# A change to a kernel

A Trainium2 kernel in raw Bass. Each change is traced through the code before it is run; then its result is given, and at the end why.

## The inputs

From the reference program:

~~~python
kernel_name = 'mk_dlrm_tower_d1_rec_r8_d43d44'
~~~

The reference program's inputs, by name, type and shape:

~~~text
r_bottom_output: float32 [512, 128]
ids: int32 [512, 26]
tbl_0: float32 [12500, 128]
tbl_1: float32 [125000, 128]
tbl_2: float32 [1000, 128]
tbl_3: float32 [1250, 128]
tbl_4: float32 [12500, 128]
tbl_5: float32 [12500, 128]
tbl_6: float32 [1000, 128]
tbl_7: float32 [1000, 128]
tbl_8: float32 [1000, 128]
tbl_9: float32 [1250, 128]
tbl_10: float32 [1250, 128]
tbl_11: float32 [12500, 128]
tbl_12: float32 [12500, 128]
tbl_13: float32 [1000, 128]
tbl_14: float32 [12500, 128]
tbl_15: float32 [1250, 128]
tbl_16: float32 [12500, 128]
tbl_17: float32 [12500, 128]
tbl_18: float32 [12500, 128]
tbl_19: float32 [1000, 128]
tbl_20: float32 [1000, 128]
tbl_21: float32 [1000, 128]
tbl_22: float32 [1000, 128]
tbl_23: float32 [1000, 128]
tbl_24: float32 [1000, 128]
tbl_25: float32 [1000, 128]
W_top1: float32 [479, 512]
b_top1: float32 [512]
W_top2: float32 [512, 256]
b_top2: float32 [256]
W_top3: float32 [256, 1]
~~~

## The kernel

This version passes the check below.

~~~python
from contextlib import ExitStack
import concourse.bass as bass
from concourse import mybir
F32 = mybir.dt.float32
I32 = mybir.dt.int32
ALU = mybir.AluOpType
ACT = mybir.ActivationFunctionType
P = 128
B = 512
D = 128
NTAB = 26
NF = NTAB + 1
TILES = B // P
SLOT = 32
QUADS = (NF + 3) // 4
PACK = P // SLOT
HALF = 64
NMM = HALF // PACK
PAIR_COLS = NF - 1
KG = (PAIR_COLS + 3) // 4
H1, H2 = 512, 256
N1, N2 = H1 // P, H2 // P
def quad_slots(q):
    return range(4 * q, min(4 * q + 4, NF))
def build(nc, bottom, ids, tables, w1_pairs, w1_bottom, b1, w2, b2, w3, out):
    ctx = ExitStack()
    with ctx:
        def sb(name, shape, dt=F32):
            return ctx.enter_context(nc.sbuf_tensor(name, shape, dt))
        def ps(name, shape, dt=F32):
            return ctx.enter_context(nc.psum_tensor(name, shape, dt))
        def sem(name):
            return ctx.enter_context(nc.semaphore(name))
        idx = sb("idx", [P, TILES, NTAB], I32)
        emb = sb("emb", [P, TILES, NF, D])
        embT = sb("embT", [P, B, SLOT])
        pairs = sb("pairs", [P, KG, B])
        w1p = sb("w1p", [P, KG, H1])
        w1b = sb("w1b", [P, H1])
        w2s = sb("w2s", [P, N1, H2])
        w3s = sb("w3s", [P, N2])
        b1s = sb("b1s", [P, N1])
        b2s = sb("b2s", [P, N2])
        h1 = sb("h1", [P, TILES, N1, P])
        h2 = sb("h2", [P, TILES, N2, P])
        y = sb("y", [1, B])
        ident = sb("ident", [P, P])
        tr_ps = ps("tr_ps", [P, 2, 4, P])
        gram_ps = ps("gram_ps", [P, NMM, P])
        h1_ps = ps("h1_ps", [P, N1, P])
        h2_ps = ps("h2_ps", [P, 4, P])
        s_idx = sem("s_idx")
        s_bottom = sem("s_bottom")
        s_w1 = sem("s_w1")
        s_w2 = sem("s_w2")
        s_gather = [[sem(f"s_gather_{t}_{q}") for q in range(QUADS)] for t in range(TILES)]
        s_ident0 = sem("s_ident0")
        s_ident = sem("s_ident")
        s_pad = sem("s_pad")
        s_tr = sem("s_tr")
        s_trD = sem("s_trD")
        s_trA = sem("s_trA")
        s_gram = sem("s_gram")
        s_pairD = sem("s_pairD")
        s_pairA = sem("s_pairA")
        s_h1mm = sem("s_h1mm")
        s_h1 = sem("s_h1")
        s_h2mm = sem("s_h2mm")
        s_h2 = sem("s_h2")
        s_ymm = sem("s_ymm")
        s_y = sem("s_y")
        s_out = sem("s_out")
        block = ctx.enter_context(nc.Block())
        @block.sync
        def _(sp):
            sp.dma_start(idx[:], ids.rearrange("(t p) f -> p t f", p=P)).then_inc(s_idx, 16)
            sp.dma_start(emb[:, :, 0, :], bottom.rearrange("(t p) d -> p t d", p=P)).then_inc(s_bottom, 16)
            sp.dma_start(w1p[:], w1_pairs).then_inc(s_w1, 16)
            sp.dma_start(w1b[:], w1_bottom).then_inc(s_w1, 16)
            sp.dma_start(b1s[:], b1).then_inc(s_w1, 16)
            sp.dma_start(w2s[:], w2.rearrange("(k p) n -> p k n", p=P)).then_inc(s_w2, 16)
            sp.dma_start(b2s[:], b2).then_inc(s_w2, 16)
            sp.dma_start(w3s[:], w3).then_inc(s_w2, 16)
            sp.wait_ge(s_y, TILES)
            sp.dma_start(out.rearrange("b o -> o b"), y[:]).then_inc(s_out, 16)
            sp.wait_ge(s_out, 16)
        @block.gpsimd
        def _(pool):
            nc.gpsimd.memset(ident[:], 0.0).then_inc(s_ident0, 1)
            pool.wait_ge(s_ident0, 1)
            nc.gpsimd.affine_select(out=ident[:], in_=ident[:], compare_op=ALU.not_equal, fill=1.0, base=0,
                                    pattern=[[-1, P]], channel_multiplier=1).then_inc(s_ident, 1)
            pool.wait_ge(s_idx, 16)
            for t in range(TILES):
                for q in range(QUADS):
                    for slot in quad_slots(q):
                        if slot:
                            f = slot - 1
                            pool.indirect_dma_start(
                                emb[:, t, slot, :], None, tables[f],
                                bass.IndirectOffsetOnAxis(ap=idx[:, t, f:f + 1], axis=0),
                            ).then_inc(s_gather[t][q], 16)
        def quad_number(t, q):
            return t * QUADS + q
        def wait_embT(eng, t, q):
            n = quad_number(t, q)
            eng.wait_ge(s_trD, n // 2 + 1)
            if n:
                eng.wait_ge(s_trA, (n + 1) // 2)
        @block.tensor
        def _(pe):
            def transposes(t, q):
                n = quad_number(t, q)
                if n >= 2:
                    pe.wait_ge(s_trA if n % 2 else s_trD, n // 2)
                if q == 0 and t == 0:
                    pe.wait_ge(s_bottom, 16)
                pe.wait_ge(s_gather[t][q], 16 * sum(1 for s in quad_slots(q) if s))
                for k, slot in enumerate(quad_slots(q)):
                    last = nc.tensor.transpose(tr_ps[:, n % 2, k, :], emb[:, t, slot, :], ident[:])
                last.then_inc(s_tr, 1)
            def gram(t, h):
                g = 2 * t + h
                if h == 0:
                    wait_embT(pe, t, QUADS - 1)
                if g:
                    pe.wait_ge(s_pairD, g)
                    pe.wait_ge(s_pairA, g)
                for m in range(NMM):
                    b0 = t * P + h * HALF + m * PACK
                    last = nc.tensor.matmul(gram_ps[:, m, 0:PACK * PAIR_COLS],
                                            embT[:, b0:b0 + PACK, :].rearrange("p b s -> p (b s)"),
                                            embT[:, b0:b0 + PACK, 1:NF], start=True, stop=True)
                last.then_inc(s_gram, 1)
            def layer1(t):
                pe.wait_ge(s_pairD, 2 * t + 2)
                pe.wait_ge(s_pairA, 2 * t + 2)
                if t:
                    pe.wait_ge(s_h1, N1 * t)
                bs = slice(t * P, (t + 1) * P)
                for n in range(N1):
                    ns = slice(n * P, (n + 1) * P)
                    nc.tensor.matmul(h1_ps[:, n, :], w1b[:, ns], embT[:, bs, 0], start=True, stop=False)
                    for g in range(KG):
                        rows = min(4, PAIR_COLS - 4 * g) * SLOT
                        last = nc.tensor.matmul(h1_ps[:, n, :], w1p[0:rows, g, ns], pairs[0:rows, g, bs],
                                                start=False, stop=(g == KG - 1))
                last.then_inc(s_h1mm, 1)
            def layer2(t):
                pe.wait_ge(s_h1, N1 * (t + 1))
                if t:
                    pe.wait_ge(s_h2, N2 * t)
                    pe.wait_ge(s_y, t)
                for n in range(N2):
                    for k in range(N1):
                        last = nc.tensor.matmul(h2_ps[:, n, :], w2s[:, k, n * P:(n + 1) * P], h1[:, t, k, :],
                                                start=(k == 0), stop=(k == N1 - 1))
                last.then_inc(s_h2mm, 1)
            def layer3(t):
                pe.wait_ge(s_h2, N2 * (t + 1))
                for k in range(N2):
                    last = nc.tensor.matmul(h2_ps[0:1, 2, :], w3s[:, k:k + 1], h2[:, t, k, :],
                                            start=(k == 0), stop=(k == N2 - 1))
                last.then_inc(s_ymm, 1)
            pe.wait_ge(s_ident, 1)
            for t in range(TILES + 1):
                for q in range(QUADS):
                    if t:
                        if q == 0:
                            if t == 1:
                                pe.wait_ge(s_pad, 1)
                            gram(t - 1, 0)
                        if q == 1:
                            gram(t - 1, 1)
                        if q == 2:
                            if t == 1:
                                pe.wait_ge(s_w1, 48)
                            layer1(t - 1)
                        if q == 3:
                            if t == 1:
                                pe.wait_ge(s_w2, 48)
                            layer2(t - 1)
                        if q == 4:
                            layer3(t - 1)
                    if t < TILES:
                        transposes(t, q)
        def move_quad(copy, t, q, done):
            n = quad_number(t, q)
            w = len(quad_slots(q))
            copy(embT[:, t * P:(t + 1) * P, 4 * q:4 * q + w].rearrange("p b s -> p s b"),
                 tr_ps[:, n % 2, 0:w, :]).then_inc(done, 1)
        def move_pairs(copy, t, h, samples, done):
            b0 = t * P + h * HALF
            for s in samples:
                for jj in range(4):
                    gs = len(range(jj, PAIR_COLS, 4))
                    src = gram_ps[s * SLOT:(s + 1) * SLOT, :, s * PAIR_COLS + jj:(s + 1) * PAIR_COLS:4]
                    dst = pairs[jj * SLOT:(jj + 1) * SLOT, 0:gs, b0 + s:b0 + HALF:PACK]
                    last = copy(dst.rearrange("p g m -> p m g"), src)
            last.then_inc(done, 1)
        @block.vector
        def _(dve):
            nc.vector.memset(embT[:, :, NF:SLOT], 0.0).then_inc(s_pad, 1)
            for t in range(TILES + 1):
                for q in range(QUADS):
                    if t and q < 2:
                        dve.wait_ge(s_gram, 2 * (t - 1) + q + 1)
                        move_pairs(nc.vector.tensor_copy, t - 1, q, (0, 1), s_pairD)
                    if t < TILES and quad_number(t, q) % 2 == 0:
                        dve.wait_ge(s_tr, quad_number(t, q) + 1)
                        move_quad(nc.vector.tensor_copy, t, q, s_trD)
        @block.scalar
        def _(act):
            for t in range(TILES + 1):
                for q in range(QUADS):
                    if t and q < 2:
                        act.wait_ge(s_gram, 2 * (t - 1) + q + 1)
                        move_pairs(nc.scalar.copy, t - 1, q, (2, 3), s_pairA)
                    if t and q == 2:
                        act.wait_ge(s_h1mm, t)
                        for n in range(N1):
                            nc.scalar.activation(h1[:, t - 1, n, :], h1_ps[:, n, :], ACT.Relu,
                                                 bias=b1s[:, n:n + 1]).then_inc(s_h1, 1)
                    if t and q == 3:
                        act.wait_ge(s_h2mm, t)
                        for n in range(N2):
                            nc.scalar.activation(h2[:, t - 1, n, :], h2_ps[:, n, :], ACT.Relu,
                                                 bias=b2s[:, n:n + 1]).then_inc(s_h2, 1)
                    if t and q == 4:
                        act.wait_ge(s_ymm, t)
                        nc.scalar.copy(y[:, (t - 1) * P:t * P], h2_ps[0:1, 2, :]).then_inc(s_y, 1)
                    if t < TILES and quad_number(t, q) % 2 == 1:
                        act.wait_ge(s_tr, quad_number(t, q) + 1)
                        move_quad(nc.scalar.copy, t, q, s_trA)
def kernel(**inputs):
    import numpy as np
    import concourse.bacc as bacc
    from concourse.bass_utils import run_bass_kernel_spmd
    npairs = NF * (NF - 1) // 2
    w1 = np.asarray(inputs["W_top1"])
    i, j = np.triu_indices(NF, k=1)
    w1_pairs = np.zeros((P, KG, H1), w1.dtype)
    w1_pairs[SLOT * ((j - 1) % 4) + i, (j - 1) // 4] = w1[:npairs]
    laid = {
        "bottom": inputs["r_bottom_output"],
        "ids": inputs["ids"],
        "w1_pairs": w1_pairs,
        "w1_bottom": w1[npairs:],
        "b1": np.asarray(inputs["b_top1"]).reshape(N1, P).T,
        "w2": inputs["W_top2"],
        "b2": np.asarray(inputs["b_top2"]).reshape(N2, P).T,
        "w3": np.asarray(inputs["W_top3"]).reshape(N2, P).T,
    }
    for f in range(NTAB):
        laid[f"tbl_{f}"] = inputs[f"tbl_{f}"]
    nc = bacc.Bacc("TRN2", target_bir_lowering=False, num_devices=1)
    arrays, aps = {}, {}
    for name, a in laid.items():
        a = np.ascontiguousarray(a)
        arrays[f"in_{name}"] = a
        aps[name] = nc.dram_tensor(f"in_{name}", a.shape, mybir.dt.from_np(a.dtype), kind="ExternalInput").ap()
    out = nc.dram_tensor("out_y", (B, 1), F32, kind="ExternalOutput").ap()
    build(nc, aps["bottom"], aps["ids"], [aps[f"tbl_{f}"] for f in range(NTAB)], aps["w1_pairs"], aps["w1_bottom"],
          aps["b1"], aps["w2"], aps["b2"], aps["w3"], out)
    r = run_bass_kernel_spmd(nc, [arrays], core_ids=[0])
    return r.results[0]["out_y"]
~~~

## The check

Each version is built for the chip and then run in the instruction-level simulator with its race detector on. The run must end, and the outputs must be finite and agree with the reference within bounds. A version can fail by a data race, a semaphore race, a deadlock, NaN or inf, wrong values, a read of memory that it has not written, or a refusal by the build. The simulator fills memory that was never written with NaN and refuses most reads of bytes that still belong to an earlier tile.

## Change 1, to the kernel above

~~~diff
--- before.py
+++ after.py
@@ -2,27 +2,70 @@
 import concourse.bass as bass
 from concourse import mybir
 F32 = mybir.dt.float32
+F32R = mybir.dt.float32r
 I32 = mybir.dt.int32
 ALU = mybir.AluOpType
 ACT = mybir.ActivationFunctionType
 P = 128
 B = 512
 D = 128
-NTAB = 26
+TILES = B // P
+LAST = TILES - 1
+VOCAB = [12500, 125000, 1000, 1250, 12500, 12500, 1000, 1000, 1000, 1250, 1250, 12500, 12500, 1000, 12500, 1250, 12500,
+         12500, 12500, 1000, 1000, 1000, 1000, 1000, 1000, 1000]
+NTAB = len(VOCAB)
 NF = NTAB + 1
-TILES = B // P
+PAIRS = NF * (NF - 1) // 2
+CHUNKS = 8
+TROWS = 1000
+TP = TROWS // CHUNKS
+ONEHOT = 6
+ONEHOT_TABLES = [f for f in range(NTAB) if VOCAB[f] == TROWS][:ONEHOT]
+GATHER_TABLES = [f for f in range(NTAB) if f not in ONEHOT_TABLES]
+SLOT_TABLE = [None] + ONEHOT_TABLES + GATHER_TABLES
+GATHERED = len(GATHER_TABLES)
+FIRST_GATHERED = 1 + ONEHOT
+QUADS = (GATHERED + 3) // 4
 SLOT = 32
-QUADS = (NF + 3) // 4
 PACK = P // SLOT
 HALF = 64
 NMM = HALF // PACK
-PAIR_COLS = NF - 1
-KG = (PAIR_COLS + 3) // 4
+COLS = NF - 1
+KG = (COLS + 3) // 4
 H1, H2 = 512, 256
 N1, N2 = H1 // P, H2 // P
+LATE_QUADS = 1
+EARLY_COLS = FIRST_GATHERED + 4 * (QUADS - LATE_QUADS) - 1
+LATE_COLS = COLS - EARLY_COLS
+EARLY_KG = EARLY_COLS // 4
 def quad_slots(q):
-    return range(4 * q, min(4 * q + 4, NF))
-def build(nc, bottom, ids, tables, w1_pairs, w1_bottom, b1, w2, b2, w3, out):
+    first = FIRST_GATHERED + 4 * q
+    return range(first, min(first + 4, NF))
+def plan():
+    steps = [("bottom", 0, 0)]
+    for i in range(max(ONEHOT, QUADS)):
+        if i < ONEHOT:
+            steps.append(("onehot", 0, i))
+        if i < QUADS:
+            steps.append(("quad", 0, i))
+    for t in range(1, TILES):
+        prev = [("gram", t - 1, 0), ("gram", t - 1, 1), ("layer1", t - 1, 0), ("layer2", t - 1, 0), ("layer3", t - 1, 0)]
+        for q in range(QUADS):
+            if t == LAST and q == QUADS - 1:
+                steps += prev
+                prev = []
+                steps.append(("gram", LAST, 0))
+            elif prev:
+                steps.append(prev.pop(0))
+            steps.append(("quad", t, q))
+        steps += prev
+    return steps + [("gram", LAST, 1), ("late_gram", LAST, 0), ("early_layer1", LAST, 0), ("late_layer1", LAST, 0),
+                    ("late_layer2", LAST, 0), ("late_layer3", LAST, 0)]
+STEPS = plan()
+TURNS = [s for s in STEPS if s[0] in ("bottom", "onehot", "quad", "late_gram")]
+def turn(step, t, i):
+    return TURNS.index((step, t, i))
+def build(nc, bottom, ids, ids_onehot, tables, w1_pairs, w1_bottom, b1, w2, b2, w3, out):
     ctx = ExitStack()
     with ctx:
         def sb(name, shape, dt=F32):
@@ -32,7 +75,14 @@
         def sem(name):
             return ctx.enter_context(nc.semaphore(name))
         idx = sb("idx", [P, TILES, NTAB], I32)
-        emb = sb("emb", [P, TILES, NF, D])
+        idb = sb("idb", [TP, ONEHOT, B], I32)
+        rowid = sb("rowid", [TP, CHUNKS])
+        raw = sb("raw", [TP, 2, CHUNKS, D])
+        hi = sb("hi", [TP, 2, CHUNKS, D], F32R)
+        lo = sb("lo", [TP, 2, CHUNKS, D], F32R)
+        pick = sb("pick", [TP, CHUNKS, B], F32R)
+        bot = sb("bot", [P, TILES, D])
+        emb = sb("emb", [P, 2, GATHERED, D])
         embT = sb("embT", [P, B, SLOT])
         pairs = sb("pairs", [P, KG, B])
         w1p = sb("w1p", [P, KG, H1])
@@ -41,25 +91,32 @@
         w3s = sb("w3s", [P, N2])
         b1s = sb("b1s", [P, N1])
         b2s = sb("b2s", [P, N2])
-        h1 = sb("h1", [P, TILES, N1, P])
-        h2 = sb("h2", [P, TILES, N2, P])
+        h1 = sb("h1", [P, 2, N1, P])
+        h2 = sb("h2", [P, 2, N2, P])
         y = sb("y", [1, B])
         ident = sb("ident", [P, P])
-        tr_ps = ps("tr_ps", [P, 2, 4, P])
+        turn_ps = ps("turn_ps", [P, 2, 4, P])
         gram_ps = ps("gram_ps", [P, NMM, P])
         h1_ps = ps("h1_ps", [P, N1, P])
         h2_ps = ps("h2_ps", [P, 4, P])
         s_idx = sem("s_idx")
+        s_idb = sem("s_idb")
         s_bottom = sem("s_bottom")
+        s_raw = [sem(f"s_raw_{b}") for b in range(2)]
         s_w1 = sem("s_w1")
         s_w2 = sem("s_w2")
         s_gather = [[sem(f"s_gather_{t}_{q}") for q in range(QUADS)] for t in range(TILES)]
         s_ident0 = sem("s_ident0")
         s_ident = sem("s_ident")
+        s_rowid = sem("s_rowid")
         s_pad = sem("s_pad")
-        s_tr = sem("s_tr")
-        s_trD = sem("s_trD")
-        s_trA = sem("s_trA")
+        s_hi = sem("s_hi")
+        s_lo = sem("s_lo")
+        s_pick = sem("s_pick")
+        s_picked = sem("s_picked")
+        s_turn = sem("s_turn")
+        s_turnD = sem("s_turnD")
+        s_turnA = sem("s_turnA")
         s_gram = sem("s_gram")
         s_pairD = sem("s_pairD")
         s_pairA = sem("s_pairA")
@@ -69,13 +126,31 @@
         s_h2 = sem("s_h2")
         s_ymm = sem("s_ymm")
         s_y = sem("s_y")
+        s_last1mm = sem("s_last1mm")
+        s_last1D = sem("s_last1D")
+        s_last1A = sem("s_last1A")
+        s_last2mm = sem("s_last2mm")
+        s_last2D = sem("s_last2D")
+        s_last2A = sem("s_last2A")
         s_out = sem("s_out")
         block = ctx.enter_context(nc.Block())
+        def load_table(eng, k):
+            f = ONEHOT_TABLES[k]
+            src = tables[f].rearrange("(p c) d -> p c d", c=CHUNKS)
+            whole = TP // 16 * 16
+            eng.dma_start(raw[0:whole, k % 2], src[0:whole]).then_inc(s_raw[k % 2], 16)
+            eng.dma_start(raw[whole:TP, k % 2], src[whole:TP]).then_inc(s_raw[k % 2], 16)
         @block.sync
         def _(sp):
             sp.dma_start(idx[:], ids.rearrange("(t p) f -> p t f", p=P)).then_inc(s_idx, 16)
-            sp.dma_start(emb[:, :, 0, :], bottom.rearrange("(t p) d -> p t d", p=P)).then_inc(s_bottom, 16)
-            sp.dma_start(w1p[:], w1_pairs).then_inc(s_w1, 16)
+            load_table(sp, 0)
+            sp.dma_start(bot[:], bottom.rearrange("(t p) d -> p t d", p=P)).then_inc(s_bottom, 16)
+            load_table(sp, 1)
+            for k in range(2, ONEHOT):
+                sp.wait_ge(s_lo, k - 1)
+                load_table(sp, k)
+                if k == 3:
+                    sp.dma_start(w1p[:], w1_pairs).then_inc(s_w1, 16)
             sp.dma_start(w1b[:], w1_bottom).then_inc(s_w1, 16)
             sp.dma_start(b1s[:], b1).then_inc(s_w1, 16)
             sp.dma_start(w2s[:], w2.rearrange("(k p) n -> p k n", p=P)).then_inc(s_w2, 16)
@@ -87,165 +162,313 @@
         @block.gpsimd
         def _(pool):
             nc.gpsimd.memset(ident[:], 0.0).then_inc(s_ident0, 1)
+            nc.gpsimd.iota(rowid[:], [[1, CHUNKS]], base=0, channel_multiplier=CHUNKS,
+                           allow_small_or_imprecise_dtypes=True).then_inc(s_rowid, 1)
             pool.wait_ge(s_ident0, 1)
             nc.gpsimd.affine_select(out=ident[:], in_=ident[:], compare_op=ALU.not_equal, fill=1.0, base=0,
                                     pattern=[[-1, P]], channel_multiplier=1).then_inc(s_ident, 1)
             pool.wait_ge(s_idx, 16)
             for t in range(TILES):
                 for q in range(QUADS):
+                    if t >= 2:
+                        pool.wait_ge(s_turn, turn("quad", t - 2, q) + 1)
                     for slot in quad_slots(q):
-                        if slot:
-                            f = slot - 1
-                            pool.indirect_dma_start(
-                                emb[:, t, slot, :], None, tables[f],
-                                bass.IndirectOffsetOnAxis(ap=idx[:, t, f:f + 1], axis=0),
-                            ).then_inc(s_gather[t][q], 16)
-        def quad_number(t, q):
-            return t * QUADS + q
-        def wait_embT(eng, t, q):
-            n = quad_number(t, q)
-            eng.wait_ge(s_trD, n // 2 + 1)
+                        f = SLOT_TABLE[slot]
+                        pool.indirect_dma_start(
+                            emb[:, t % 2, slot - FIRST_GATHERED, :], None, tables[f],
+                            bass.IndirectOffsetOnAxis(ap=idx[:, t, f:f + 1], axis=0),
+                        ).then_inc(s_gather[t][q], 16)
+        def wait_turns(eng, n):
+            eng.wait_ge(s_turnD, n // 2 + 1)
             if n:
-                eng.wait_ge(s_trA, (n + 1) // 2)
+                eng.wait_ge(s_turnA, (n + 1) // 2)
         @block.tensor
         def _(pe):
-            def transposes(t, q):
-                n = quad_number(t, q)
+            def bank_free(n):
                 if n >= 2:
-                    pe.wait_ge(s_trA if n % 2 else s_trD, n // 2)
-                if q == 0 and t == 0:
-                    pe.wait_ge(s_bottom, 16)
-                pe.wait_ge(s_gather[t][q], 16 * sum(1 for s in quad_slots(q) if s))
-                for k, slot in enumerate(quad_slots(q)):
-                    last = nc.tensor.transpose(tr_ps[:, n % 2, k, :], emb[:, t, slot, :], ident[:])
-                last.then_inc(s_tr, 1)
+                    pe.wait_ge(s_turnA if n % 2 else s_turnD, n // 2)
+            def turn_bottom(n):
+                bank_free(n)
+                pe.wait_ge(s_ident, 1)
+                pe.wait_ge(s_bottom, 16)
+                for t in range(TILES):
+                    last = nc.tensor.transpose(turn_ps[:, n % 2, t, :], bot[:, t, :], ident[:])
+                last.then_inc(s_turn, 1)
+            def turn_quad(n, t, q):
+                bank_free(n)
+                slots = quad_slots(q)
+                pe.wait_ge(s_gather[t][q], 16 * len(slots))
+                for k, slot in enumerate(slots):
+                    last = nc.tensor.transpose(turn_ps[:, n % 2, k, :], emb[:, t % 2, slot - FIRST_GATHERED, :], ident[:])
+                last.then_inc(s_turn, 1)
+            def onehot(n, k):
+                bank_free(n)
+                pe.wait_ge(s_hi, k + 1)
+                pe.wait_ge(s_lo, k + 1)
+                acc = turn_ps[:, n % 2, :, :].rearrange("p t b -> p (t b)")
+                for c in range(CHUNKS):
+                    pe.wait_ge(s_pick, k * CHUNKS + c + 1)
+                    nc.tensor.matmul(acc, hi[:, k % 2, c, :], pick[:, c, :], start=(c == 0), stop=False)
+                    last = nc.tensor.matmul(acc, lo[:, k % 2, c, :], pick[:, c, :], start=False, stop=(c == CHUNKS - 1))
+                    if c < CHUNKS - 1:
+                        last.then_inc(s_picked, 1)
+                last.then_inc(s_turn, 1)
             def gram(t, h):
                 g = 2 * t + h
-                if h == 0:
-                    wait_embT(pe, t, QUADS - 1)
+                wait_turns(pe, turn("quad", t, QUADS - 1 - (LATE_QUADS if t == LAST else 0)))
+                if t == 0:
+                    pe.wait_ge(s_pad, 1)
                 if g:
                     pe.wait_ge(s_pairD, g)
                     pe.wait_ge(s_pairA, g)
+                cols = EARLY_COLS if t == LAST else COLS
                 for m in range(NMM):
                     b0 = t * P + h * HALF + m * PACK
-                    last = nc.tensor.matmul(gram_ps[:, m, 0:PACK * PAIR_COLS],
+                    last = nc.tensor.matmul(gram_ps[:, m, 0:PACK * cols],
                                             embT[:, b0:b0 + PACK, :].rearrange("p b s -> p (b s)"),
-                                            embT[:, b0:b0 + PACK, 1:NF], start=True, stop=True)
+                                            embT[:, b0:b0 + PACK, 1:1 + cols], start=True, stop=True)
                 last.then_inc(s_gram, 1)
+            def late_gram(n):
+                bank_free(n)
+                wait_turns(pe, turn("quad", LAST, QUADS - 1))
+                w = PACK * LATE_COLS
+                bank = turn_ps[:, n % 2, :, :].rearrange("p t b -> p (t b)")
+                for m in range(P // PACK):
+                    b0 = LAST * P + m * PACK
+                    last = nc.tensor.matmul(bank[:, m * w:(m + 1) * w],
+                                            embT[:, b0:b0 + PACK, :].rearrange("p b s -> p (b s)"),
+                                            embT[:, b0:b0 + PACK, 1 + EARLY_COLS:NF], start=True, stop=True)
+                last.then_inc(s_turn, 1)
+            def layer1_part(acc, t, n, first, end):
+                bs = slice(t * P, (t + 1) * P)
+                ns = slice(n * P, (n + 1) * P)
+                for g in range(first, end):
+                    rows = P if g < 0 else min(4, COLS - 4 * g) * SLOT
+                    last = nc.tensor.matmul(acc, w1b[:, ns] if g < 0 else w1p[0:rows, g, ns],
+                                            embT[:, bs, 0] if g < 0 else pairs[0:rows, g, bs],
+                                            start=(g < 0), stop=(g == KG - 1))
+                return last
             def layer1(t):
+                if t == 0:
+                    pe.wait_ge(s_w1, 48)
                 pe.wait_ge(s_pairD, 2 * t + 2)
                 pe.wait_ge(s_pairA, 2 * t + 2)
                 if t:
                     pe.wait_ge(s_h1, N1 * t)
-                bs = slice(t * P, (t + 1) * P)
                 for n in range(N1):
-                    ns = slice(n * P, (n + 1) * P)
-                    nc.tensor.matmul(h1_ps[:, n, :], w1b[:, ns], embT[:, bs, 0], start=True, stop=False)
-                    for g in range(KG):
-                        rows = min(4, PAIR_COLS - 4 * g) * SLOT
-                        last = nc.tensor.matmul(h1_ps[:, n, :], w1p[0:rows, g, ns], pairs[0:rows, g, bs],
-                                                start=False, stop=(g == KG - 1))
+                    last = layer1_part(h1_ps[:, n, :], t, n, -1, KG)
                 last.then_inc(s_h1mm, 1)
             def layer2(t):
+                if t == 0:
+                    pe.wait_ge(s_w2, 48)
                 pe.wait_ge(s_h1, N1 * (t + 1))
                 if t:
                     pe.wait_ge(s_h2, N2 * t)
                     pe.wait_ge(s_y, t)
                 for n in range(N2):
                     for k in range(N1):
-                        last = nc.tensor.matmul(h2_ps[:, n, :], w2s[:, k, n * P:(n + 1) * P], h1[:, t, k, :],
+                        last = nc.tensor.matmul(h2_ps[:, n, :], w2s[:, k, n * P:(n + 1) * P], h1[:, t % 2, k, :],
                                                 start=(k == 0), stop=(k == N1 - 1))
                 last.then_inc(s_h2mm, 1)
             def layer3(t):
                 pe.wait_ge(s_h2, N2 * (t + 1))
                 for k in range(N2):
-                    last = nc.tensor.matmul(h2_ps[0:1, 2, :], w3s[:, k:k + 1], h2[:, t, k, :],
+                    last = nc.tensor.matmul(h2_ps[0:1, N2, :], w3s[:, k:k + 1], h2[:, t % 2, k, :],
                                             start=(k == 0), stop=(k == N2 - 1))
                 last.then_inc(s_ymm, 1)
-            pe.wait_ge(s_ident, 1)
-            for t in range(TILES + 1):
-                for q in range(QUADS):
-                    if t:
-                        if q == 0:
-                            if t == 1:
-                                pe.wait_ge(s_pad, 1)
-                            gram(t - 1, 0)
-                        if q == 1:
-                            gram(t - 1, 1)
-                        if q == 2:
-                            if t == 1:
-                                pe.wait_ge(s_w1, 48)
-                            layer1(t - 1)
-                        if q == 3:
-                            if t == 1:
-                                pe.wait_ge(s_w2, 48)
-                            layer2(t - 1)
-                        if q == 4:
-                            layer3(t - 1)
-                    if t < TILES:
-                        transposes(t, q)
-        def move_quad(copy, t, q, done):
-            n = quad_number(t, q)
-            w = len(quad_slots(q))
-            copy(embT[:, t * P:(t + 1) * P, 4 * q:4 * q + w].rearrange("p b s -> p s b"),
-                 tr_ps[:, n % 2, 0:w, :]).then_inc(done, 1)
-        def move_pairs(copy, t, h, samples, done):
-            b0 = t * P + h * HALF
+            last1 = [gram_ps[:, 4 * n, :] for n in range(N1)]
+            last2 = [h2_ps[:, 0, :], h1_ps[:, 0, :]]
+            for step, t, i in STEPS:
+                if step == "bottom":
+                    turn_bottom(turn(step, t, i))
+                if step == "onehot":
+                    onehot(turn(step, t, i), i)
+                if step == "quad":
+                    turn_quad(turn(step, t, i), t, i)
+                if step == "gram":
+                    gram(t, i)
+                if step == "layer1":
+                    layer1(t)
+                if step == "layer2":
+                    layer2(t)
+                if step == "layer3":
+                    layer3(t)
+                if step == "late_gram":
+                    late_gram(turn(step, t, i))
+                if step == "early_layer1":
+                    pe.wait_ge(s_pairD, 2 * TILES)
+                    pe.wait_ge(s_pairA, 2 * TILES)
+                    for n in range(N1):
+                        layer1_part(last1[n], t, n, -1, EARLY_KG)
+                if step == "late_layer1":
+                    pe.wait_ge(s_pairD, 2 * TILES + 1)
+                    pe.wait_ge(s_pairA, 2 * TILES + 1)
+                    for n in range(N1):
+                        layer1_part(last1[n], t, n, EARLY_KG, KG).then_inc(s_last1mm, 1)
+                if step == "late_layer2":
+                    pe.wait_ge(s_h2, N2 * LAST)
+                    pe.wait_ge(s_y, LAST)
+                    for k in range(N1):
+                        pe.wait_ge(s_last1A if k % 2 else s_last1D, k // 2 + 1)
+                        for n in range(N2):
+                            last = nc.tensor.matmul(last2[n], w2s[:, k, n * P:(n + 1) * P], h1[:, t % 2, k, :],
+                                                    start=(k == 0), stop=(k == N1 - 1))
+                            if k == N1 - 1:
+                                last.then_inc(s_last2mm, 1)
+                if step == "late_layer3":
+                    for k in range(N2):
+                        pe.wait_ge(s_last2A if k % 2 else s_last2D, 1)
+                        last = nc.tensor.matmul(gram_ps[0:1, 0, :], w3s[:, k:k + 1], h2[:, t % 2, k, :],
+                                                start=(k == 0), stop=(k == N2 - 1))
+                    last.then_inc(s_ymm, 1)
+        def move_turned(copy, n, step, t, i, done):
+            if step == "bottom":
+                src, dst = turn_ps[:, n % 2, :, :].rearrange("p t b -> p (t b)"), embT[:, :, 0]
+            elif step == "onehot":
+                src, dst = turn_ps[:, n % 2, :, :].rearrange("p t b -> p (t b)"), embT[:, :, 1 + i]
+            else:
+                slots = quad_slots(i)
+                src = turn_ps[:, n % 2, 0:len(slots), :]
+                dst = embT[:, t * P:(t + 1) * P, slots[0]:slots[-1] + 1].rearrange("p b s -> p s b")
+            copy(dst, src).then_inc(done, 1)
+        def move_pairs(copy, products, b0, nb, samples, first_col, end_col, done):
+            cols = end_col - first_col
             for s in samples:
-                for jj in range(4):
-                    gs = len(range(jj, PAIR_COLS, 4))
-                    src = gram_ps[s * SLOT:(s + 1) * SLOT, :, s * PAIR_COLS + jj:(s + 1) * PAIR_COLS:4]
-                    dst = pairs[jj * SLOT:(jj + 1) * SLOT, 0:gs, b0 + s:b0 + HALF:PACK]
+                for r in range(4):
+                    own = [c for c in range(first_col, end_col) if c % 4 == r]
+                    if not own:
+                        continue
+                    at = s * cols + own[0] - first_col
+                    src = products[s * SLOT:(s + 1) * SLOT, :, at:at + 4 * (len(own) - 1) + 1:4]
+                    dst = pairs[r * SLOT:(r + 1) * SLOT, own[0] // 4:own[0] // 4 + len(own), b0 + s:b0 + nb:PACK]
                     last = copy(dst.rearrange("p g m -> p m g"), src)
             last.then_inc(done, 1)
+        def move_gram(copy, t, h, samples, done):
+            cols = EARLY_COLS if t == LAST else COLS
+            move_pairs(copy, gram_ps[:, :, 0:PACK * cols], t * P + h * HALF, HALF, samples, 0, cols, done)
+        def move_late(copy, n, samples, done):
+            w = PACK * LATE_COLS
+            bank = turn_ps[:, n % 2, :, :].rearrange("p t b -> p (t b)")[:, 0:w * (P // PACK)]
+            move_pairs(copy, bank.rearrange("p (m w) -> p m w", w=w), LAST * P, P, samples, EARLY_COLS, COLS, done)
         @block.vector
         def _(dve):
-            nc.vector.memset(embT[:, :, NF:SLOT], 0.0).then_inc(s_pad, 1)
-            for t in range(TILES + 1):
-                for q in range(QUADS):
-                    if t and q < 2:
-                        dve.wait_ge(s_gram, 2 * (t - 1) + q + 1)
-                        move_pairs(nc.vector.tensor_copy, t - 1, q, (0, 1), s_pairD)
-                    if t < TILES and quad_number(t, q) % 2 == 0:
-                        dve.wait_ge(s_tr, quad_number(t, q) + 1)
-                        move_quad(nc.vector.tensor_copy, t, q, s_trD)
+            def prepare(k):
+                for c in range(CHUNKS):
+                    if k:
+                        if c < CHUNKS - 1:
+                            dve.wait_ge(s_picked, (k - 1) * (CHUNKS - 1) + c + 1)
+                        else:
+                            dve.wait_ge(s_turn, turn("onehot", 0, k - 1) + 1)
+                    nc.vector.tensor_scalar(pick[:, c, :], idb[:, k, :], rowid[:, c:c + 1], None,
+                                            ALU.is_equal).then_inc(s_pick, 1)
+            def low_parts(k):
+                dve.wait_ge(s_hi, k + 1)
+                nc.vector.tensor_tensor(lo[:, k % 2], raw[:, k % 2], hi[:, k % 2], ALU.subtract).then_inc(s_lo, 1)
+            dve.wait_ge(s_rowid, 1)
+            dve.wait_ge(s_idb, 16)
+            prepare(0)
+            low_parts(0)
+            for step, t, i in STEPS:
+                if step == "onehot" and i + 1 < ONEHOT:
+                    prepare(i + 1)
+                    low_parts(i + 1)
+                if step == "onehot" and i == 0:
+                    nc.vector.memset(embT[:, :, NF:SLOT], 0.0)
+                    nc.vector.memset(embT[:, LAST * P:B, 1 + EARLY_COLS:NF], 0.0).then_inc(s_pad, 1)
+                if step in ("bottom", "onehot", "quad"):
+                    n = turn(step, t, i)
+                    if n % 2 == 0:
+                        dve.wait_ge(s_turn, n + 1)
+                        if step == "quad" and t == LAST and i >= QUADS - LATE_QUADS:
+                            dve.wait_ge(s_pad, 1)
+                            dve.wait_ge(s_gram, 2 * TILES)
+                        move_turned(nc.vector.tensor_copy, n, step, t, i, s_turnD)
+                if step == "gram":
+                    dve.wait_ge(s_gram, 2 * t + i + 1)
+                    move_gram(nc.vector.tensor_copy, t, i, (0, 1), s_pairD)
+                if step == "late_gram":
+                    n = turn(step, t, i)
+                    dve.wait_ge(s_turn, n + 1)
+                    move_late(nc.vector.tensor_copy, n, (0, 1), s_pairD)
+                if step == "late_layer1":
+                    for n in range(0, N1, 2):
+                        dve.wait_ge(s_last1mm, n + 1)
+                        nc.vector.tensor_scalar(h1[:, t % 2, n, :], gram_ps[:, 4 * n, :], b1s[:, n:n + 1], 0.0,
+                                                ALU.add, ALU.max).then_inc(s_last1D, 1)
+                if step == "late_layer2":
+                    dve.wait_ge(s_last2mm, 1)
+                    nc.vector.tensor_scalar(h2[:, t % 2, 0, :], h2_ps[:, 0, :], b2s[:, 0:1], 0.0,
+                                            ALU.add, ALU.max).then_inc(s_last2D, 1)
+                if step == "late_layer3":
+                    dve.wait_ge(s_ymm, TILES)
+                    nc.vector.tensor_copy(y[:, t * P:(t + 1) * P], gram_ps[0:1, 0, :]).then_inc(s_y, 1)
         @block.scalar
         def _(act):
-            for t in range(TILES + 1):
-                for q in range(QUADS):
-                    if t and q < 2:
-                        act.wait_ge(s_gram, 2 * (t - 1) + q + 1)
-                        move_pairs(nc.scalar.copy, t - 1, q, (2, 3), s_pairA)
-                    if t and q == 2:
-                        act.wait_ge(s_h1mm, t)
-                        for n in range(N1):
-                            nc.scalar.activation(h1[:, t - 1, n, :], h1_ps[:, n, :], ACT.Relu,
-                                                 bias=b1s[:, n:n + 1]).then_inc(s_h1, 1)
-                    if t and q == 3:
-                        act.wait_ge(s_h2mm, t)
-                        for n in range(N2):
-                            nc.scalar.activation(h2[:, t - 1, n, :], h2_ps[:, n, :], ACT.Relu,
-                                                 bias=b2s[:, n:n + 1]).then_inc(s_h2, 1)
-                    if t and q == 4:
-                        act.wait_ge(s_ymm, t)
-                        nc.scalar.copy(y[:, (t - 1) * P:t * P], h2_ps[0:1, 2, :]).then_inc(s_y, 1)
-                    if t < TILES and quad_number(t, q) % 2 == 1:
-                        act.wait_ge(s_tr, quad_number(t, q) + 1)
-                        move_quad(nc.scalar.copy, t, q, s_trA)
+            act.dma_start(idb[:].rearrange("p k b -> p (k b)"),
+                          ids_onehot.rearrange("k b -> (k b)").partition_broadcast(TP)).then_inc(s_idb, 16)
+            def high_parts(k):
+                if k >= 2:
+                    act.wait_ge(s_turn, turn("onehot", 0, k - 2) + 1)
+                act.wait_ge(s_raw[k % 2], 32 * (k // 2 + 1))
+                nc.scalar.copy(hi[:, k % 2], raw[:, k % 2]).then_inc(s_hi, 1)
+            high_parts(0)
+            for step, t, i in STEPS:
+                if step == "onehot" and i + 1 < ONEHOT:
+                    high_parts(i + 1)
+                if step in ("bottom", "onehot", "quad"):
+                    n = turn(step, t, i)
+                    if n % 2:
+                        act.wait_ge(s_turn, n + 1)
+                        if step == "quad" and t == LAST and i >= QUADS - LATE_QUADS:
+                            act.wait_ge(s_pad, 1)
+                            act.wait_ge(s_gram, 2 * TILES)
+                        move_turned(nc.scalar.copy, n, step, t, i, s_turnA)
+                if step == "gram":
+                    act.wait_ge(s_gram, 2 * t + i + 1)
+                    move_gram(nc.scalar.copy, t, i, (2, 3), s_pairA)
+                if step == "late_gram":
+                    n = turn(step, t, i)
+                    act.wait_ge(s_turn, n + 1)
+                    move_late(nc.scalar.copy, n, (2, 3), s_pairA)
+                if step == "layer1":
+                    act.wait_ge(s_h1mm, t + 1)
+                    for n in range(N1):
+                        nc.scalar.activation(h1[:, t % 2, n, :], h1_ps[:, n, :], ACT.Relu,
+                                             bias=b1s[:, n:n + 1]).then_inc(s_h1, 1)
+                if step == "layer2":
+                    act.wait_ge(s_h2mm, t + 1)
+                    for n in range(N2):
+                        nc.scalar.activation(h2[:, t % 2, n, :], h2_ps[:, n, :], ACT.Relu,
+                                             bias=b2s[:, n:n + 1]).then_inc(s_h2, 1)
+                if step == "layer3":
+                    act.wait_ge(s_ymm, t + 1)
+                    nc.scalar.copy(y[:, t * P:(t + 1) * P], h2_ps[0:1, N2, :]).then_inc(s_y, 1)
+                if step == "late_layer1":
+                    for n in range(1, N1, 2):
+                        act.wait_ge(s_last1mm, n + 1)
+                        nc.scalar.activation(h1[:, t % 2, n, :], gram_ps[:, 4 * n, :], ACT.Relu,
+                                             bias=b1s[:, n:n + 1]).then_inc(s_last1A, 1)
+                if step == "late_layer2":
+                    act.wait_ge(s_last2mm, 2)
+                    nc.scalar.activation(h2[:, t % 2, 1, :], h1_ps[:, 0, :], ACT.Relu,
+                                         bias=b2s[:, 1:2]).then_inc(s_last2A, 1)
 def kernel(**inputs):
     import numpy as np
     import concourse.bacc as bacc
     from concourse.bass_utils import run_bass_kernel_spmd
-    npairs = NF * (NF - 1) // 2
+    feature = np.array([0] + [f + 1 for f in SLOT_TABLE[1:]])
+    i, j = np.triu_indices(NF, k=1)
+    low, high = np.minimum(feature[i], feature[j]), np.maximum(feature[i], feature[j])
+    row = low * NF - low * (low + 1) // 2 + high - low - 1
     w1 = np.asarray(inputs["W_top1"])
-    i, j = np.triu_indices(NF, k=1)
     w1_pairs = np.zeros((P, KG, H1), w1.dtype)
-    w1_pairs[SLOT * ((j - 1) % 4) + i, (j - 1) // 4] = w1[:npairs]
+    w1_pairs[SLOT * ((j - 1) % 4) + i, (j - 1) // 4] = w1[row]
     laid = {
         "bottom": inputs["r_bottom_output"],
         "ids": inputs["ids"],
+        "ids_onehot": np.asarray(inputs["ids"])[:, ONEHOT_TABLES].T,
         "w1_pairs": w1_pairs,
-        "w1_bottom": w1[npairs:],
+        "w1_bottom": w1[PAIRS:],
         "b1": np.asarray(inputs["b_top1"]).reshape(N1, P).T,
         "w2": inputs["W_top2"],
         "b2": np.asarray(inputs["b_top2"]).reshape(N2, P).T,
@@ -260,7 +483,7 @@
         arrays[f"in_{name}"] = a
         aps[name] = nc.dram_tensor(f"in_{name}", a.shape, mybir.dt.from_np(a.dtype), kind="ExternalInput").ap()
     out = nc.dram_tensor("out_y", (B, 1), F32, kind="ExternalOutput").ap()
-    build(nc, aps["bottom"], aps["ids"], [aps[f"tbl_{f}"] for f in range(NTAB)], aps["w1_pairs"], aps["w1_bottom"],
-          aps["b1"], aps["w2"], aps["b2"], aps["w3"], out)
+    build(nc, aps["bottom"], aps["ids"], aps["ids_onehot"], [aps[f"tbl_{f}"] for f in range(NTAB)], aps["w1_pairs"],
+          aps["w1_bottom"], aps["b1"], aps["w2"], aps["b2"], aps["w3"], out)
     r = run_bass_kernel_spmd(nc, [arrays], core_ids=[0])
     return r.results[0]["out_y"]
~~~

### Trace

1. Hunks, in order.
- Constants: six 1000-row tables become one-hot. `SLOT_TABLE` gives slots 1-6 to them and 7-26 to 20 gathered tables; `QUADS`=5; `EARLY_COLS`=22, `LATE_COLS`=4, `EARLY_KG`=5. `plan()` fixes `STEPS` and `TURNS`.
- Allocation: `idb`, `rowid`, `raw`, `hi`, `lo`, `pick`, `bot` added; `emb`, `h1`, `h2` become two-deep; `turn_ps` replaces `tr_ps`; new semaphores.
- Sync: `load_table`, with s_raw[0..1]. Pool: iota, and gathers into `emb[:, t % 2]`.
- Tensor: bottom turn, one-hot matmuls, split last tile. `wait_turns` replaces `wait_embT`.
- Vector and scalar: `prepare`, `low_parts`, `high_parts`, moves, memsets, last-tile layers.
- Host: pair weights reordered, `ids_onehot` added.

2. Space. PSUM: `turn_ps` 2 banks, `gram_ps` 16*128*4 = 8192 bytes = 4 banks, `h1_ps` 1, `h2_ps` 1: exactly 8. SBUF per partition: `embT` 65536, `emb` 20480, `pick` 16384, `pairs` and `w1p` 14336 each, `idb` 12288, three 8192-byte buffers and the small ones come to about 181 KiB, well below the 208 KiB the Trainium skill gives.

3. The turn order by hand. `steps = [("bottom", 0, 0)]` is turn 0. The loop runs i over max(6, 5) = 6. i=0: onehot 0 is turn 1, quad 0 is turn 2. i=1: 3, 4. i=4: onehot 4 is 9, quad 4 is 10. i=5: only onehot 5, turn 11. Tile 1 quads are 12-16, tile 2 17-21, tile 3 22-26, `late_gram` 27. Even turns are moved by Vector (`s_turnD`), odd by Scalar (`s_turnA`).

4. Table loads. `whole` = 112, so each table is two DMAs and 32 on its s_raw. Scalar waits `32 * (k // 2 + 1)`. Is raw reused too early? Load k waits `s_lo` >= k-1, so `low_parts(k-2)` has read it, and that step waited `s_hi`. Closed, for the semaphore counts also.

5. One-hot data. `rowid[p, c]` = 8p + c matches `"(p c) d -> p c d"`. `pick[:, c, :]` for k>=1 waits `s_picked` >= 7(k-1)+c+1, and chunk 7 waits the previous onehot's `s_turn`. `hi` waits onehot k-2; `lo` follows `prepare(k)`, which already waited onehot k-1. Operands are 125 partitions, moving width 512, one bank. No reuse fault is found here.

6. Does gram of tile 0 wait for everything it reads? The line is `wait_turns(pe, turn("quad", t, QUADS - 1 - (LATE_QUADS if t == LAST else 0)))`. For t=0 that is turn 10: `eng.wait_ge(s_turnD, n // 2 + 1)` is 6 (turns 0, 2, ..., 10), and `eng.wait_ge(s_turnA, (n + 1) // 2)` is 5 (turns 1, 3, 5, 7, 9). Turn 11, which fills slot 6, is the sixth `s_turnA` increment and is not covered.

7. Who else could cover slot 6? gram reads `embT[:, b0:b0 + PACK, :]`, all 32 slots, and `1:1 + cols`. Slot 6 comes only from `dst = ... embT[:, :, 1 + i]` with i=5, a Scalar copy after `act.wait_ge(s_turn, n + 1)`, that is 12. PE's program order is quad 4 (turn 10), onehot 5 (turn 11), gram(0, 0). onehot 5 raises `s_turn` to 12 at its last matmul; gram follows. The other waits of gram(0, 0) are `s_pad` >= 1 (memsets in the onehot 0 step) and none for g=0. `bank_free(11)` needs `s_turnA` >= 5 only. So nothing orders the Scalar write of slot 6 before the PE read.

8. Is the copy possibly always earlier by some other wait? Scalar can start it only when onehot 5 has ended, and the next PE instruction is the gram matmul, whose `s_turnA` >= 5 was already met by `bank_free(11)`. The remaining `s_turnD` >= 6 is the Vector copy of quad 4, which runs beside onehot 5's sixteen matmuls and is not tied to the Scalar copy. The order is thus missing, and the two accesses are very close in time. The first samples' slot 6 may still be unwritten, so NaN may also be read. gram(0, 1) waits `s_pairA` >= 1, which Scalar raises after its turn 11 copy, so only gram(0, 0) is exposed. Followed to the failure.

9. Later tiles. gram(1, 0) waits turn 16: `s_turnD` 9 and `s_turnA` 8, which includes turn 11. For the last tile it waits turn 25: 13 and 13. Both cover all slots needed.

10. Last tile deadlock question. Vector's quad 4 (turn 26) waits `s_gram` >= 8, so gram(LAST, 1) must run first; PE issues that after `turn_quad` 26, needing `s_pairD` and `s_pairA` >= 7. Both engines move gram(LAST, 0) before turn 26's copy in `STEPS`. The chain is acyclic.

11. Late gram. Slots 23-26 are memset to zero before gram reads them, and the quad copy waits `s_gram` >= 8. 32 outputs of 16 columns fill 512 columns of one bank, each a single start/stop matmul, so cleared `has_written` bits lose nothing. `bank_free(27)` waits `s_turnA` >= 13, turn 25. Columns 22-25 land in groups 5 and 6; early layer 1 reads groups 0-4. Weights for i >= j are zero, so zeroed early rows do no harm.

12. Bank reuse at the end. `last1` uses `gram_ps[:, 4 * n, :]`, one bank each, after both pair counts reach 8. `last2[1]` is the `h1_ps` bank, whose Scalar readers ended before `layer2(2)`. `late_layer3` follows the `s_last1D` and `s_last2` waits. The gather ring waits `turn("quad", t - 2, q) + 1`. All close.

13. Weighing. One fault stands: gram(0, 0) reads slot 6 of `embT` with no wait on turn 11's Scalar copy. The missing order holds on every schedule; NaN or an unwritten read would be its by-product. The race detector's report of the unordered PE read and Scalar write in SBUF is the forecast first failure.

Verdict before the run: it fails with a data race (chance of passing: 4 in 100).

### Result

The version read memory that it had not written, or went out of bounds.

~~~text
RuntimeError: Attempt to read data for sbuf tensor embT (id: 15) accessed memory that's partially uninitialized
~~~

## Trying a fix

Steps 6 to 8 found it. The partially uninitialized `embT` is slot 6 of tile 0, read by gram(0, 0) while `s_turnA` is only required to reach 5. A repair must wait for turn 11, `s_turnA` >= 6, on PE; gram's `t == 0` branch is the narrowest place.

~~~diff
--- before.py
+++ after.py
@@ -219,4 +219,5 @@
                 if t == 0:
                     pe.wait_ge(s_pad, 1)
+                    wait_turns(pe, turn("onehot", 0, ONEHOT - 1))
                 if g:
                     pe.wait_ge(s_pairD, g)
~~~

`wait_turns` for turn 11 asks `s_turnD` >= 6 and `s_turnA` >= 6, so turns 0 to 11 and the pad memsets precede both grams of tile 0. Scalar reaches that copy before its gram step and needs only `s_turn` >= 12, which PE has already raised, so no cycle forms. Later tiles already count turn 11. No space is added. The remaining risk is a fault in the last tile or in the one-hot values that the early stop hid. Chance of passing: 90 in 100.

The patched version passed the check.

The pass confirms the missing wait on turn 11; the patched version was not run on a chip. It cures the fault by adding that order on PE. Given up is only the overlap of gram(0, 0) with the turn 11 copy, which was never safe. For gram(0, 1) the added wait is already met. The turn passed to gram's first `wait_turns` could be mended instead.

## Why change 1 failed

The rule is in the code: a gram may read `embT` only after every copy whose values it needs. Before the change, all slots but the padding came from quads, so waiting for a tile's last quad covered them. `plan()` broke that for tile 0 by placing onehot 5 after quad 4. A chip would be exposed too (not run): the Trainium skill says engines synchronise only through semaphores, so the matmul could take stale bytes.

The trace in hindsight. Steps 6 to 8 found the missing wait, and their counts hold. Step 13 went wrong: "The race detector's report of the unordered PE read and Scalar write in SBUF is the forecast first failure." It assumed, without checking, that the detector reports before the read itself is refused, and it called the unwritten read a "by-product".

Step 7 already held the facts against that. Slot 6 has one writer, a copy that starts only when the last matmul of onehot 5 has ended, while PE goes on to the reader in program order, with no wait for that copy. The read therefore likely comes while the slot has never been written. Step 3's "Even turns are moved by Vector (`s_turnD`), odd by Scalar (`s_turnA`)" is too broad: turn 27, `late_gram`, is moved by both engines, which count it on `s_pairD` and `s_pairA`. The failure does not turn on that.

The other recounted numbers stand: about 181 KiB of SBUF, eight PSUM banks, and turns 16 and 25 covering tiles 1 and 3 (tile 2, which step 9 leaves out, waits for turn 21). The trace named no second fault, and the patched version showed none.

To carry over. When a wait counts turns up to a named step, check that no other producer of values that the reader needs has a later turn in the plan, unless another wait covers it. If the missed write is the first ever to those bytes and a matmul's read comes before it, expect the unwritten-read report rather than a race report.
